# A change to a kernel

A Trainium2 kernel in raw Bass. Each change is traced through the code before it is run; then its result is given, and at the end why.

## The reference

~~~python
import numpy as np
import jax
import jax.numpy as jnp
def _softmax(x, axis=-1):
    return jax.nn.softmax(x, axis=axis)
def _gelu(x):
    return jax.nn.gelu(x, approximate=True)
def _silu(x):
    return jax.nn.silu(x)
def _sigmoid(x):
    return jax.nn.sigmoid(x)
def _layernorm(x, axis=-1, eps=1e-05):
    m = jnp.mean(x, axis=axis, keepdims=True)
    v = jnp.var(x, axis=axis, keepdims=True)
    return (x - m) / jnp.sqrt(v + eps)
def _scatter_add(tgt, idx, src, axis=0):
    return tgt.at[idx].add(src)
def _segment_sum(src, seg, n):
    return jax.ops.segment_sum(src, seg, n)
kernel_name = 'mk_adj_preln_d1_adj_r2_3937d6'
def setup_inputs(seed: int=0):
    np.random.seed(seed)
    _w = jnp.asarray
    def _rec_inputs():
        import jax
        import jax.numpy as jnp
        _gk = jax.random.key(seed)
        x = 7.22e-05 + 1 * jax.random.normal(jax.random.fold_in(_gk, 1), (8, 2048, 128), jnp.float32)
        _a = jax.random.bernoulli(jax.random.fold_in(_gk, 2), 0.000976562, (2048, 2048))
        _a = jnp.logical_or(_a, jnp.swapaxes(_a, -1, -2))
        _a = jnp.logical_or(_a, jnp.eye(2048, dtype=bool))
        _af = _a.astype(jnp.float32)
        _af = _af * jax.random.uniform(jax.random.fold_in(_gk, 3), (2048, 2048), jnp.float32, 0.05, 0.119748)
        adj = _af
        return (x, adj)
    x, adj = _rec_inputs()
    def _L0_gnn_setup():
        import jax, jax.numpy as jnp
        import numpy as np
        B, N, F_IN, F_OUT = (8, 2048, 128, 128)
        key = jax.random.key(seed)
        k1, k2, k3 = jax.random.split(key, 3)
        H = jax.random.normal(k1, (B, N, F_IN), dtype=jnp.float32)
        W = jax.random.normal(k2, (F_IN, F_OUT), dtype=jnp.float32) * (1.0 / np.sqrt(F_IN))
        A = jax.random.normal(k3, (N, N), dtype=jnp.float32) * (1.414 * np.sqrt(2.0 / (N + N)))
        return {'H': H, 'W': W, 'A': A}
    _L0_gnn_all = _L0_gnn_setup()
    _L0_gnn_in = {k: v for k, v in _L0_gnn_all.items() if k in ('W',)}
    del _L0_gnn_all
    return {'x': x, 'adj': adj, 'L0_gnn_W': _L0_gnn_in['W']}
def reference(x, adj, L0_gnn_W):
    import jax
    import jax.numpy as jnp
    def _L0_gnn_ref(H, W, A):
        import jax, jax.numpy as jnp
        import numpy as np
        B, N, F_IN, F_OUT = (8, 2048, 128, 128)
        HW = jnp.einsum('bnf,fo->bno', H, W)
        A_norm = jax.nn.relu((A + A.T) * 0.5)
        D = jnp.sum(A_norm, axis=1)
        D_safe = jnp.where(D > 0, D, 1.0)
        d_inv_sqrt = jnp.where(D > 0, D_safe ** (-0.5), 0.0)
        DAD = d_inv_sqrt[:, None] * A_norm * d_inv_sqrt[None, :]
        L_norm = jnp.eye(N, dtype=H.dtype) - DAD
        out = jnp.einsum('nm,bmo->bno', L_norm, HW)
        return jax.nn.relu(out)
    h = jnp.maximum(_layernorm(x, axis=-1), 0.0)
    x = x + _L0_gnn_ref(h, L0_gnn_W, adj)
    return x
_drawn_inputs = setup_inputs
def setup_inputs(seed=0):
    import zlib
    import numpy as np
    out = dict(_drawn_inputs(seed))
    spreads = {}
    factors = {}
    for name, (base, spread) in spreads.items():
        noise = np.random.default_rng([zlib.crc32(name.encode()), seed]).standard_normal(out[name].shape)
        drawn = base * np.exp(spread * noise) if base else spread * noise
        out[name] = jnp.asarray(drawn.astype(out[name].dtype))
    for name, factor in factors.items():
        out[name] = (out[name] * factor).astype(out[name].dtype)
    return out
~~~

## The kernel

This version passes the check below.

~~~python
from contextlib import ExitStack
import concourse.bass as bass
from concourse import mybir
from concourse.alu_op_type import AluOpType as ALU
F32 = mybir.dt.float32
F16 = mybir.dt.float16
U32 = mybir.dt.uint32
ACT = mybir.ActivationFunctionType
AX_X = mybir.AxisListType.X
P = 128
GRP = 4
WIDE = GRP * P
EPS = 1e-5
H_SCALE = 2.0 ** 10
W_SCALE = 2.0 ** 10
G_SCALE = 2.0 ** -18
DVE_MIRRORS = (3,)
LN_BATCH = 2
LN_SLOTS = 4
LN_OPS = 7
SPARES = 2
LEAD = 2
ACCS = 6
XN = 2
SUMS = 3
H_EARLY = 1
H_LEAD = 3
def gnn_layer(nc, x, adj, w, out):
    B, N, F = x.shape
    T = N // P
    G = T // GRP
    HALVES = B // GRP
    STAGES = HALVES * G
    TILES = STAGES * GRP
    STEPS = G * T
    assert (HALVES, F, w.shape[1]) == (2, P, P)
    steps = [(i, j) for j in range(G) for i in range(j + 1)]
    pairs = [s for s, (i, j) in enumerate(steps) if i < j]
    done = {}
    for s in range(len(steps)):
        left = [p for p in pairs if p < s and p not in done]
        done |= {p: s for p in left}
    mirrors_at = {s: [p for p in pairs if done[p] == s] for s in range(len(steps))}
    FRONT = len(steps)
    x_step = [1, 1, 2, 2, 3, 3, 4, 4, 5, 5, 6, 6, 7, 7, 9, 9]
    stat_slot = [s + 1 - FRONT for s in x_step[:14]] + [0, 0]
    h_slot = [max(0, u - H_LEAD) if u >= H_EARLY else -1 for u in range(T)]
    h_slot += [12 + 3 * k for k in range(T)]
    stat_slot += [h_slot[T + k - k % LN_BATCH] - 5 + k % LN_BATCH for k in range(T)]
    h_at, stat_at = {}, {}
    for u in range(HALVES * T):
        h_at.setdefault(h_slot[u], []).append(u)
        stat_at.setdefault(stat_slot[u], []).append(u)
    assert [u for slot in sorted(h_at) for u in h_at[slot]] == list(range(HALVES * T))
    assert [u for slot in sorted(stat_at) for u in stat_at[slot]] == list(range(HALVES * T))
    x_v = x.rearrange("(h b) (t p) f -> h t p b f", b=GRP, p=P)
    x_rows = x.rearrange("b (g i p) f -> b g p i f", i=GRP, p=P)
    out_rows = out.rearrange("b (g i p) f -> b g p i f", i=GRP, p=P)
    adj_v = adj.rearrange("(i k p) m -> i p k m", k=GRP, p=P)
    with ExitStack() as ctx:
        def sb(name, shape, dt=F32):
            return ctx.enter_context(nc.sbuf_tensor(name, shape, dt))
        def sem(name):
            return ctx.enter_context(nc.semaphore(name))
        S = sb("S", [P, T, N])
        L16 = S[:].bitcast(F16)
        hbuf = sb("hbuf", [P, HALVES * T, 2, WIDE], F16)
        spare = sb("spare", [P, SPARES, WIDE], F16)
        xn = sb("xn", [P, XN, WIDE])
        g16 = sb("g16", [P, 2, 2, WIDE], F16)
        res = sb("res", [P, 2, WIDE])
        sums = sb("sums", [P, SUMS, WIDE])
        dsv = sb("dsv", [P, 2, WIDE])
        ident = sb("ident", [P, P])
        w16 = sb("w16", [P, 2, P], F16)
        svec = sb("svec", [P, P])
        stats = sb("stats", [P, 2, GRP, 6])
        mv = sb("mv", [P, LN_SLOTS, GRP, 2])
        lnt = sb("lnt", [P, 2, 4, LN_BATCH * GRP])
        mhalf = sb("mhalf", [P, LN_BATCH * GRP])
        dsafe = sb("dsafe", [P, T])
        dpos = sb("dpos", [P, T])
        dneg = sb("dneg", [P, T])
        dminus = sb("dminus", [P, T])
        gmax = sb("gmax", [P, 4])
        ones, w_abs, w_raw, w_inv = (res[:, 0, i * P:(i + 1) * P] for i in range(4))
        w_sum, w_sb = (res[:, 1, i * P:(i + 1) * P] for i in range(2))
        deg = xn[:, 0, 0:4 * T].rearrange("p (i t) -> p i t", i=4)
        deg_part = xn[:, 1, 0:T * G].rearrange("p (t c) -> p t c", t=T)
        ps = ctx.enter_context(nc.psum_tensor("ps", [P, 8, WIDE], F32))
        def x_buf(u, b0=0, b1=GRP):
            home = hbuf[:, u + T if u < T else u].rearrange("p c w -> p (c w)").bitcast(F32)
            return home[:, b0 * P:b1 * P]
        def xn_buf(u, b0=0, b1=GRP):
            return x_buf(u, b0, b1) if u < T else xn[:, u % XN, b0 * P:b1 * P]
        def l_hi(t):
            if t < SPARES:
                return spare[:, t, :]
            g, mt = (t - SPARES) // T, (t - SPARES) % T
            return L16[:, mt, (2 * g + 1) * WIDE:(2 * g + 2) * WIDE]
        def l_lo(t):
            return L16[:, t % T, 2 * (t // T) * WIDE:(2 * (t // T) + 1) * WIDE]
        def s_piece(t):
            return S[:, t % T, (t // T) * WIDE:(t // T + 1) * WIDE]
        adj_in = [[sem(f"adj_in{i}_{j}") for j in range(G)] for i in range(G)]
        w_in = sem("w_in")
        x_in = [sem(f"x_in{u}") for u in range(T)]
        x2_in = [sem(f"x2_in{s}") for s in range(4)]
        sums_in = [sem(f"sums_in{s}") for s in range(SUMS)]
        out_done = [sem(f"out_done{s}") for s in range(SUMS)]
        ident_zero = sem("ident_zero")
        ident_ready = sem("ident_ready")
        w_chain = sem("w_chain")
        w_summed = sem("w_summed")
        a_turned = sem("a_turned")
        a_added = sem("a_added")
        s_ready = sem("s_ready")
        m_turned = sem("m_turned")
        m_taken_act = sem("m_taken_act")
        m_taken_dve = sem("m_taken_dve")
        deg_chain = sem("deg_chain")
        deg_safe = sem("deg_safe")
        deg_root = sem("deg_root")
        max_ready = sem("max_ready")
        max_turned = sem("max_turned")
        d_ready = sem("d_ready")
        stats_raw = sem("stats_raw")
        stats_ready = sem("stats_ready")
        ln_chain = sem("ln_chain")
        xn_ready = sem("xn_ready")
        h_hi_ready = sem("h_hi_ready")
        h_lo_ready = sem("h_lo_ready")
        s_diag = sem("s_diag")
        l_hi_ready = sem("l_hi_ready")
        l_lo_ready = sem("l_lo_ready")
        acc_done = sem("acc_done")
        g_hi_ready = sem("g_hi_ready")
        g_lo_ready = sem("g_lo_ready")
        prod_done = sem("prod_done")
        prod_taken = sem("prod_taken")
        dsv_ready = sem("dsv_ready")
        sum_ready = sem("sum_ready")
        def wait_x(eng, u):
            if u < T:
                eng.wait_ge(x_in[u], 16)
            else:
                eng.wait_ge(x2_in[u % 4], 16 * ((u - T) // 4 + 1))
        block = ctx.enter_context(nc.Block())
        @block.sync
        def _(sp):
            def load_x(u):
                done = x_in[u] if u < T else x2_in[u % 4]
                sp.dma_start(x_buf(u).rearrange("p (b f) -> p b f", b=GRP), x_v[u // T, u % T]).then_inc(done, 16)
            def load_sums(e):
                s, b = e // GRP, e % GRP
                sp.dma_start(sums[:, e % SUMS, :].rearrange("p (i f) -> p i f", i=GRP),
                             x_rows[GRP * (s // G) + b, s % G]).then_inc(sums_in[e % SUMS], 16)
            def store_sums(e):
                s, b = e // GRP, e % GRP
                sp.wait_ge(sum_ready, e + 1)
                sp.dma_start(out_rows[GRP * (s // G) + b, s % G],
                             sums[:, e % SUMS, :].rearrange("p (i f) -> p i f", i=GRP)).then_inc(out_done[e % SUMS], 16)
            def load_adj(i, j):
                sp.dma_start(S[:, GRP * i:GRP * (i + 1), j * WIDE:(j + 1) * WIDE],
                             adj_v[i][:, :, j * WIDE:(j + 1) * WIDE]).then_inc(adj_in[i][j], 16)
            sp.dma_start(w_raw, w).then_inc(w_in, 16)
            for s, (i, j) in enumerate(steps):
                load_adj(i, j)
                if i < j:
                    load_adj(j, i)
                for u in range(T):
                    if x_step[u] == s:
                        load_x(u)
            for e in range(SUMS):
                load_sums(e)
            for k in range(T):
                sp.wait_ge(h_hi_ready, k + 1)
                sp.wait_ge(h_lo_ready, k + 1)
                if k >= 4:
                    sp.wait_ge(x2_in[k % 4], 16 * (k // 4))
                load_x(T + k)
            for e in range(TILES):
                store_sums(e)
                if e + SUMS < TILES:
                    sp.wait_ge(out_done[e % SUMS], 16 * (e // SUMS + 1))
                    load_sums(e + SUMS)
            for s in range(SUMS):
                sp.wait_ge(out_done[s], 16 * ((TILES - 1 - s) // SUMS + 1))
        @block.gpsimd
        def _(pool):
            nc.gpsimd.memset(ident[:], 0.0).then_inc(ident_zero, 1)
            nc.gpsimd.memset(mhalf[:], -0.5).then_inc(ident_zero, 1)
            pool.wait_ge(ident_zero, 2)
            nc.gpsimd.affine_select(out=ident[:], in_=ident[:], compare_op=ALU.not_equal, fill=1.0, base=0,
                                    pattern=[[-1, P]], channel_multiplier=1).then_inc(ident_ready, 1)
            def normalise(first):
                k = first // LN_BATCH
                slot = first % LN_SLOTS
                neg_mean, v, y, t = (lnt[:, k % 2, i, :] for i in range(4))
                mean, var = (mv[:, slot:slot + LN_BATCH, :, i].rearrange("p u b -> p (u b)") for i in range(2))
                at = LN_OPS * k
                pool.wait_ge(stats_ready, first + LN_BATCH)
                nc.gpsimd.tensor_scalar(v, var, 1.0, EPS, ALU.mult, ALU.add).then_inc(ln_chain, 1)
                nc.gpsimd.tensor_scalar(neg_mean, mean, -1.0, 0.0, ALU.mult, ALU.add).then_inc(ln_chain, 1)
                pool.wait_ge(ln_chain, at + 1)
                nc.gpsimd.tensor_tensor(y, v, mhalf[:], ALU.pow).then_inc(ln_chain, 1)
                pool.wait_ge(ln_chain, at + 3)
                nc.gpsimd.tensor_tensor(t, v, y, ALU.mult).then_inc(ln_chain, 1)
                pool.wait_ge(ln_chain, at + 4)
                nc.gpsimd.tensor_tensor(t, t, y, ALU.mult).then_inc(ln_chain, 1)
                pool.wait_ge(ln_chain, at + 5)
                nc.gpsimd.tensor_scalar(t, t, -0.5 * H_SCALE, 1.5 * H_SCALE, ALU.mult, ALU.add).then_inc(ln_chain, 1)
                pool.wait_ge(ln_chain, at + 6)
                nc.gpsimd.tensor_tensor(y, y, t, ALU.mult).then_inc(ln_chain, 1)
                pool.wait_ge(ln_chain, at + 7)
                for u in range(first, first + LN_BATCH):
                    if u >= T + XN:
                        pool.wait_ge(h_lo_ready, u - XN + 1)
                    for b in range(GRP):
                        c = (u - first) * GRP + b
                        last = nc.gpsimd.tensor_scalar(xn_buf(u, b, b + 1), x_buf(u, b, b + 1), neg_mean[:, c:c + 1],
                                                       y[:, c:c + 1], ALU.add, ALU.mult)
                    last.then_inc(xn_ready, 1)
            def scale_rows(s):
                if s >= 2:
                    pool.wait_ge(prod_taken, GRP * (s - 1))
                g = s % G
                nc.gpsimd.tensor_tensor(
                    dsv[:, s % 2, :].rearrange("p (i f) -> p i f", i=GRP),
                    svec[:].unsqueeze(1).to_broadcast([P, GRP, P]),
                    dpos[:, GRP * g:GRP * (g + 1)].unsqueeze(2).to_broadcast([P, GRP, P]),
                    ALU.mult).then_inc(dsv_ready, 1)
            def add_x(e):
                pool.wait_ge(prod_taken, e + 1)
                pool.wait_ge(sums_in[e % SUMS], 16 * (e // SUMS + 1))
                nc.gpsimd.tensor_tensor(sums[:, e % SUMS, :], res[:, e % 2, :], sums[:, e % SUMS, :],
                                        ALU.add).then_inc(sum_ready, 1)
            for u in range(0, T, LN_BATCH):
                normalise(u)
            pool.wait_ge(d_ready, 2)
            for s in range(2):
                scale_rows(s)
            for tau in range(STEPS):
                for u in stat_at.get(tau - 1, []):
                    if u > T and u % LN_BATCH == LN_BATCH - 1:
                        normalise(u - LN_BATCH + 1)
                s = tau // T
                if s and 1 <= tau % T <= GRP:
                    add_x(GRP * (s - 1) + tau % T - 1)
                    if tau % T == GRP:
                        scale_rows(s + 1)
            for e in range(GRP * (G - 1), TILES):
                add_x(e)
                if e % GRP == GRP - 1 and G < e // GRP + 2 < STAGES:
                    scale_rows(e // GRP + 2)
        @block.scalar
        def _(act):
            act.wait_ge(ident_ready, 1)
            nc.scalar.activation(gmax[:, 3:4], ident[:, 0:1], ACT.Sqrt)
            def relu_s(s, k):
                i, j = steps[s]
                n = GRP * j + k
                act.wait_ge(a_added, GRP * s + k + 1)
                piece = S[:, n, i * WIDE:(i + 1) * WIDE]
                nc.scalar.activation(piece, piece, ACT.Relu, accum_out=deg_part[:, n, i:i + 1]).then_inc(s_ready, 1)
            def take_mirror(s, k):
                i, j = steps[s]
                r = GRP * i + k
                act.wait_ge(m_turned, GRP * pairs.index(s) + k + 1)
                nc.scalar.activation(S[:, r, j * WIDE:(j + 1) * WIDE], ps[:, 4 + k, :], ACT.Copy,
                                     accum_out=deg_part[:, r, j:j + 1]).then_inc(m_taken_act, 1)
            def split_h_hi(u):
                act.wait_ge(xn_ready, u + 1)
                nc.scalar.activation(hbuf[:, u, 0, :], xn_buf(u), ACT.Relu).then_inc(h_hi_ready, 1)
            def split_l_hi(t):
                if t >= SPARES:
                    act.wait_ge(l_lo_ready, t - SPARES + 1)
                g, mt = t // T, t % T
                if mt // GRP == g:
                    act.wait_ge(s_diag, mt + 1)
                nc.scalar.activation(l_hi(t), s_piece(t), ACT.Copy, scale=dneg[:, mt:mt + 1]).then_inc(l_hi_ready, 1)
            def split_g_hi(e):
                act.wait_ge(acc_done, e + 1)
                if e >= 2:
                    act.wait_ge(prod_done, e - 1)
                nc.scalar.activation(g16[:, e % 2, 0, :], ps[:, e % ACCS, :], ACT.Copy,
                                     scale=G_SCALE).then_inc(g_hi_ready, 1)
            for s in range(len(steps)):
                for k in range(GRP):
                    relu_s(s, k)
                    for p in mirrors_at[s]:
                        if k not in DVE_MIRRORS:
                            take_mirror(p, k)
                for u in h_at.get(s - FRONT, []):
                    split_h_hi(u)
            act.wait_ge(deg_safe, 1)
            nc.scalar.activation(deg[:, 1, :], dsafe[:], ACT.Sqrt).then_inc(deg_root, 1)
            act.wait_ge(d_ready, 1)
            for t in range(LEAD):
                split_l_hi(t)
            for tau in range(STEPS):
                s = tau // T
                if s and tau % T < GRP:
                    split_g_hi(GRP * (s - 1) + tau % T)
                if tau + LEAD < STEPS:
                    split_l_hi(tau + LEAD)
                for u in h_at.get(tau, []):
                    split_h_hi(u)
            for e in range(GRP * (G - 1), TILES):
                split_g_hi(e)
        @block.vector
        def _(dve):
            def statistics(u):
                wait_x(dve, u)
                if u >= LN_SLOTS:
                    dve.wait_ge(xn_ready, u - LN_SLOTS + 1)
                for b in range(GRP):
                    nc.vector.bn_stats(stats[:, u % 2, b, :], x_buf(u, b, b + 1)).then_inc(stats_raw, 1)
                for b in range(GRP):
                    dve.wait_ge(stats_raw, GRP * u + b + 1)
                    last = nc.vector.bn_aggr(mv[:, u % LN_SLOTS, b, :], stats[:, u % 2, b, :])
                last.then_inc(stats_ready, 1)
            def split_h_lo(u):
                dve.wait_ge(h_hi_ready, u + 1)
                nc.vector.scalar_tensor_tensor(hbuf[:, u, 1, :], xn_buf(u), 0.0, hbuf[:, u, 0, :], ALU.max,
                                               ALU.subtract).then_inc(h_lo_ready, 1)
            def add_transposed(s, k):
                i, j = steps[s]
                dve.wait_ge(a_turned, GRP * s + (k + 1 if i < j else GRP))
                piece = S[:, GRP * j + k, i * WIDE:(i + 1) * WIDE]
                nc.vector.tensor_tensor(piece, ps[:, k, :], piece, ALU.add).then_inc(a_added, 1)
            def take_mirror(s, k):
                i, j = steps[s]
                r = GRP * i + k
                dve.wait_ge(m_turned, GRP * pairs.index(s) + k + 1)
                nc.vector.tensor_scalar(S[:, r, j * WIDE:(j + 1) * WIDE], ps[:, 4 + k, :], 0.0, None, ALU.max, ALU.add,
                                        accum_out=deg_part[:, r, j:j + 1]).then_inc(m_taken_dve, 1)
            def take_diag(mt):
                d = S[:, mt, mt * P:(mt + 1) * P]
                nc.vector.scalar_tensor_tensor(d, ident[:], dminus[:, mt:mt + 1], d, ALU.mult, ALU.add).then_inc(s_diag, 1)
            def split_l_lo(t):
                dve.wait_ge(l_hi_ready, t + 1)
                nc.vector.scalar_tensor_tensor(l_lo(t), s_piece(t), dneg[:, t % T:t % T + 1], l_hi(t), ALU.mult,
                                               ALU.subtract).then_inc(l_lo_ready, 1)
            def split_g_lo(e):
                dve.wait_ge(g_hi_ready, e + 1)
                nc.vector.scalar_tensor_tensor(g16[:, e % 2, 1, :], ps[:, e % ACCS, :], G_SCALE, g16[:, e % 2, 0, :],
                                               ALU.mult, ALU.subtract).then_inc(g_lo_ready, 1)
            def take_product(e):
                dve.wait_ge(prod_done, e + 1)
                dve.wait_ge(dsv_ready, e // GRP + 1)
                if e >= 2:
                    dve.wait_ge(sum_ready, e - 1)
                nc.vector.scalar_tensor_tensor(res[:, e % 2, :], ps[:, 6 + e % 2, :], 0.0, dsv[:, e // GRP % 2, :],
                                               ALU.max, ALU.mult).then_inc(prod_taken, 1)
            nc.vector.memset(ones, 1.0).then_inc(w_chain, 1)
            dve.wait_ge(w_in, 16)
            nc.vector.scalar_tensor_tensor(w_abs, w_raw, -1.0, w_raw, ALU.mult, ALU.max).then_inc(w_chain, 1)
            dve.wait_ge(w_summed, 1)
            nc.vector.tensor_scalar(w_sum, ps[:, 6, 0:P], 1e-30, None, ALU.max).then_inc(w_chain, 1)
            dve.wait_ge(w_chain, 3)
            nc.vector.tensor_scalar(w_sum.bitcast(U32), w_sum.bitcast(U32), 0x7F800000, None,
                                    ALU.bitwise_and).then_inc(w_chain, 1)
            dve.wait_ge(w_chain, 4)
            nc.vector.reciprocal(w_inv, w_sum).then_inc(w_chain, 1)
            nc.vector.tensor_scalar(svec[:], w_sum, 1.0 / (H_SCALE * W_SCALE * G_SCALE), None, ALU.mult)
            dve.wait_ge(w_chain, 5)
            nc.vector.scalar_tensor_tensor(w_sb, w_raw, W_SCALE, w_inv, ALU.mult, ALU.mult).then_inc(w_chain, 1)
            dve.wait_ge(w_chain, 6)
            nc.vector.tensor_copy(w16[:, 0, :], w_sb).then_inc(w_chain, 1)
            dve.wait_ge(w_chain, 7)
            nc.vector.tensor_tensor(w16[:, 1, :], w_sb, w16[:, 0, :], ALU.subtract).then_inc(w_chain, 1)
            for s in range(len(steps)):
                for k in range(GRP):
                    add_transposed(s, k)
                for p in mirrors_at[s]:
                    for k in DVE_MIRRORS:
                        take_mirror(p, k)
                for u in stat_at.get(s - FRONT, []):
                    statistics(u)
                for u in h_at.get(s - FRONT, []):
                    split_h_lo(u)
            D, root, y, t = (deg[:, i, :] for i in range(4))
            top, scale, unscale = (gmax[:, i:i + 1] for i in range(3))
            dve.wait_ge(s_ready, GRP * len(steps))
            dve.wait_ge(m_taken_act, (GRP - len(DVE_MIRRORS)) * len(pairs))
            dve.wait_ge(m_taken_dve, len(DVE_MIRRORS) * len(pairs))
            nc.vector.reduce_sum(D, deg_part, AX_X).then_inc(deg_chain, 1)
            dve.wait_ge(deg_chain, 1)
            nc.vector.scalar_tensor_tensor(dsafe[:], D, 0.0, D, ALU.is_le, ALU.add).then_inc(deg_safe, 1)
            dve.wait_ge(deg_safe, 1)
            nc.vector.reduce_max(top, dsafe[:], AX_X).then_inc(max_ready, 1)
            nc.vector.tensor_scalar(dminus[:], dsafe[:], -1.0, None, ALU.mult).then_inc(deg_chain, 1)
            dve.wait_ge(deg_chain, 2)
            take_diag(0)
            dve.wait_ge(max_turned, 1)
            nc.vector.reduce_max(top, ps[:, 4, 0:P], AX_X).then_inc(deg_chain, 1)
            dve.wait_ge(deg_root, 1)
            nc.vector.reciprocal(y, root).then_inc(deg_chain, 1)
            dve.wait_ge(deg_chain, 3)
            nc.vector.tensor_scalar(unscale.bitcast(U32), top.bitcast(U32), 1, 0x7F800000, ALU.logical_shift_right,
                                    ALU.bitwise_and).then_inc(deg_chain, 1)
            dve.wait_ge(deg_chain, 4)
            nc.vector.tensor_tensor(t, dsafe[:], y, ALU.mult).then_inc(deg_chain, 1)
            dve.wait_ge(deg_chain, 5)
            nc.vector.reciprocal(scale, unscale).then_inc(deg_chain, 1)
            dve.wait_ge(deg_chain, 6)
            nc.vector.tensor_tensor(t, t, y, ALU.mult).then_inc(deg_chain, 1)
            dve.wait_ge(deg_chain, 8)
            nc.vector.tensor_scalar(t, t, -0.5, 1.5, ALU.mult, ALU.add).then_inc(deg_chain, 1)
            dve.wait_ge(deg_chain, 9)
            nc.vector.tensor_tensor(y, y, t, ALU.mult).then_inc(deg_chain, 1)
            dve.wait_ge(deg_chain, 10)
            nc.vector.tensor_scalar(dneg[:], y, scale, -2.0 ** (13 - 64), ALU.mult, ALU.mult).then_inc(d_ready, 1)
            nc.vector.tensor_scalar(dpos[:], y, unscale, 2.0 ** (64 - 13), ALU.mult, ALU.mult).then_inc(d_ready, 1)
            dve.wait_ge(d_ready, 1)
            for tau in range(STEPS):
                s = tau // T
                if tau == 0:
                    for t in range(LEAD):
                        take_diag(t + 1)
                        split_l_lo(t)
                if s and tau % T < GRP:
                    split_g_lo(GRP * (s - 1) + tau % T)
                if tau + LEAD < STEPS:
                    split_l_lo(tau + LEAD)
                if s and 1 <= tau % T <= GRP:
                    take_product(GRP * (s - 1) + tau % T - 1)
                for u in h_at.get(tau, []):
                    split_h_lo(u)
                if tau < T - LEAD - 1:
                    take_diag(tau + LEAD + 1)
                for u in stat_at.get(tau, []):
                    statistics(u)
            for e in range(GRP * (G - 1), TILES):
                split_g_lo(e)
                take_product(e)
        @block.tensor
        def _(pe):
            pe.wait_ge(w_chain, 2)
            nc.tensor.matmul(ps[:, 6, 0:P], ones, w_abs, start=True, stop=True).then_inc(w_summed, 1)
            pe.wait_ge(ident_ready, 1)
            def turn_adj(s, k):
                i, j = steps[s]
                n = GRP * j + k
                if s:
                    pe.wait_ge(a_added, GRP * (s - 1) + k + 1)
                for q in range(GRP):
                    last = nc.tensor.transpose(ps[:, k, q * P:(q + 1) * P], S[:, GRP * i + q, n * P:(n + 1) * P], ident[:])
                last.then_inc(a_turned, 1)
            def turn_mirror(s, k):
                i, j = steps[s]
                r, p = GRP * i + k, pairs.index(s)
                if p:
                    if k in DVE_MIRRORS:
                        pe.wait_ge(m_taken_dve, len(DVE_MIRRORS) * (p - 1) + DVE_MIRRORS.index(k) + 1)
                    else:
                        by_act = [q for q in range(GRP) if q not in DVE_MIRRORS]
                        pe.wait_ge(m_taken_act, len(by_act) * (p - 1) + by_act.index(k) + 1)
                for q in range(GRP):
                    last = nc.tensor.transpose(ps[:, 4 + k, q * P:(q + 1) * P], S[:, GRP * j + q, r * P:(r + 1) * P], ident[:])
                last.then_inc(m_turned, 1)
            for s, (i, j) in enumerate(steps):
                pe.wait_ge(adj_in[i][j], 16)
                if i < j:
                    pe.wait_ge(adj_in[j][i], 16)
                for k in range(GRP):
                    turn_adj(s, k)
                for p in mirrors_at[s]:
                    pe.wait_ge(s_ready, GRP * (p + 1))
                    for k in range(GRP):
                        turn_mirror(p, k)
            pe.wait_ge(max_ready, 1)
            nc.tensor.transpose(ps[:, 4, 0:P], gmax[:, 0:1].to_broadcast([P, P]), ident[:]).then_inc(max_turned, 1)
            def products(s, mt, blocks):
                half, g = s // G, s % G
                u, t = half * T + mt, g * T + mt
                for b in blocks:
                    e = GRP * s + b
                    if mt == 0 and e >= ACCS:
                        pe.wait_ge(g_lo_ready, e - ACCS + 1)
                    acc, cols = ps[:, e % ACCS, :], slice(b * P, (b + 1) * P)
                    nc.tensor.matmul(acc, hbuf[:, u, 0, cols], l_hi(t), start=(mt == 0), stop=False)
                    nc.tensor.matmul(acc, hbuf[:, u, 0, cols], l_lo(t), start=False, stop=False)
                    last = nc.tensor.matmul(acc, hbuf[:, u, 1, cols], l_hi(t), start=False, stop=(mt == T - 1))
                    if mt == T - 1:
                        last.then_inc(acc_done, 1)
            def multiply_w(e):
                pe.wait_ge(g_lo_ready, e + 1)
                if e == 0:
                    pe.wait_ge(w_chain, 8)
                if e >= 2:
                    pe.wait_ge(prod_taken, e - 1)
                for i in range(GRP):
                    acc, cols = ps[:, 6 + e % 2, i * P:(i + 1) * P], slice(i * P, (i + 1) * P)
                    nc.tensor.matmul(acc, g16[:, e % 2, 0, cols], w16[:, 0, :], start=True, stop=False)
                    nc.tensor.matmul(acc, g16[:, e % 2, 0, cols], w16[:, 1, :], start=False, stop=False)
                    last = nc.tensor.matmul(acc, g16[:, e % 2, 1, cols], w16[:, 0, :], start=False, stop=True)
                last.then_inc(prod_done, 1)
            for s in range(G):
                for mt in range(T - 2):
                    pe.wait_ge(l_lo_ready, s * T + mt + 1)
                    if s == 0:
                        pe.wait_ge(h_lo_ready, mt + 1)
                    if s and mt < 2:
                        products(s, mt, (0, 1))
                        if mt == 1:
                            multiply_w(GRP * (s - 1))
                            products(s, 0, (2, 3))
                            products(s, 1, (2, 3))
                            multiply_w(GRP * (s - 1) + 1)
                    else:
                        products(s, mt, range(GRP))
                        if s and mt < GRP:
                            multiply_w(GRP * (s - 1) + mt)
                pe.wait_ge(l_lo_ready, (s + 1) * T)
                if s == 0:
                    pe.wait_ge(h_lo_ready, T)
                for b in range(GRP):
                    products(s, T - 2, [b])
                    products(s, T - 1, [b])
            pe.wait_ge(h_lo_ready, HALVES * T)
            for s in range(G, STAGES):
                for b in range(GRP):
                    for mt in range(T):
                        products(s, mt, [b])
                        if s == G and b < 2 and mt % 6 == 5:
                            multiply_w(GRP * (G - 1) + 2 * b + mt // 6)
                        if (s > G or b == 3) and mt == 5:
                            multiply_w(GRP * s + b - 1)
                        if s == G and b == 2 and mt in (5, 11):
                            multiply_w(GRP * s + mt // 6)
            multiply_w(TILES - 1)
_INS = ["x", "adj", "L0_gnn_W"]
def kernel(**inputs):
    import numpy as _np
    import concourse.bacc as _bacc
    from concourse import mybir as _mybir
    from concourse.bass_utils import run_bass_kernel_spmd as _run
    nc = _bacc.Bacc("TRN2", target_bir_lowering=False, num_devices=1, dynamic_dma_scratch_size=1024)
    arrays, args = {}, []
    for name in _INS:
        a = _np.ascontiguousarray(inputs[name])
        arrays[f"in_{name}_dram"] = a
        args.append(nc.dram_tensor(f"in_{name}_dram", a.shape, _mybir.dt.from_np(a.dtype), kind="ExternalInput").ap())
    x = arrays["in_x_dram"]
    out = nc.dram_tensor("out_0_dram", x.shape, _mybir.dt.from_np(x.dtype), kind="ExternalOutput").ap()
    gnn_layer(nc, *args, out)
    r = _run(nc, [arrays], core_ids=[0])
    return r.results[0]["out_0_dram"]
~~~

## The check

Each version is built for the chip and then run in the instruction-level simulator with its race detector on. The run must end, and the outputs must be finite and agree with the reference within bounds. A version can fail by a data race, a semaphore race, a deadlock, NaN or inf, wrong values, a read of memory that it has not written, or a refusal by the build. The simulator fills memory that was never written with NaN and refuses most reads of bytes that still belong to an earlier tile. The race detector takes semaphore waits and drains, with what follows from them, as order. Queue order serves between TensorE's matmuls and transposes, except in the row-tile case below; on another engine it does not order a compute instruction's write after an earlier compute instruction's read, whatever the distance. It also counts as data races, when nothing orders them, two engines on one PSUM bank and 32-partition quadrant, reads included; two matmuls from different row tiles of one tiling mode into one bank and quadrant; and two Pool instructions in which different Q7 cores both read or both write the same 16 partitions, the cores being counted from each operand's start partition. A wait on an engine's compute instruction covers its earlier compute instructions. Most reads of SBUF or PSUM bytes last written under another tensor's name are refused, padding included.

## Change 1, to the kernel above

~~~diff
--- before.py
+++ after.py
@@ -19,21 +19,22 @@
 LN_SLOTS = 4
 LN_OPS = 7
 SPARES = 2
-LEAD = 2
+LEAD = 6
+PAIR = 2
+W_AT = (3, 5)
 ACCS = 6
 XN = 2
 SUMS = 3
-H_EARLY = 1
-H_LEAD = 3
 def gnn_layer(nc, x, adj, w, out):
     B, N, F = x.shape
     T = N // P
     G = T // GRP
-    HALVES = B // GRP
-    STAGES = HALVES * G
-    TILES = STAGES * GRP
+    QUARTERS = B // PAIR
+    UNITS = T // PAIR
+    STAGES = QUARTERS * G
+    TILES = STAGES * PAIR
     STEPS = G * T
-    assert (HALVES, F, w.shape[1]) == (2, P, P)
+    assert (QUARTERS, F, w.shape[1]) == (4, P, P)
     steps = [(i, j) for j in range(G) for i in range(j + 1)]
     pairs = [s for s, (i, j) in enumerate(steps) if i < j]
     done = {}
@@ -42,18 +43,18 @@
         done |= {p: s for p in left}
     mirrors_at = {s: [p for p in pairs if done[p] == s] for s in range(len(steps))}
     FRONT = len(steps)
-    x_step = [1, 1, 2, 2, 3, 3, 4, 4, 5, 5, 6, 6, 7, 7, 9, 9]
-    stat_slot = [s + 1 - FRONT for s in x_step[:14]] + [0, 0]
-    h_slot = [max(0, u - H_LEAD) if u >= H_EARLY else -1 for u in range(T)]
-    h_slot += [12 + 3 * k for k in range(T)]
-    stat_slot += [h_slot[T + k - k % LN_BATCH] - 5 + k % LN_BATCH for k in range(T)]
+    x_step = [1, 2, 3, 4, 5, 6, 9, 9]
+    stat_slot = [s + 1 - FRONT for s in x_step[:6]] + [0, 0]
+    h_slot = [-2, -1, 0, 0, 0, 2, 4, 6]
+    h_slot += [16 + 6 * k for k in range(UNITS)] + [68 + 6 * k for k in range(2 * UNITS)]
+    stat_slot += [h_slot[UNITS + k - k % LN_BATCH] - 8 + k % LN_BATCH for k in range(3 * UNITS)]
     h_at, stat_at = {}, {}
-    for u in range(HALVES * T):
+    for u in range(QUARTERS * UNITS):
         h_at.setdefault(h_slot[u], []).append(u)
         stat_at.setdefault(stat_slot[u], []).append(u)
-    assert [u for slot in sorted(h_at) for u in h_at[slot]] == list(range(HALVES * T))
-    assert [u for slot in sorted(stat_at) for u in stat_at[slot]] == list(range(HALVES * T))
-    x_v = x.rearrange("(h b) (t p) f -> h t p b f", b=GRP, p=P)
+    assert [u for slot in sorted(h_at) for u in h_at[slot]] == list(range(QUARTERS * UNITS))
+    assert [u for slot in sorted(stat_at) for u in stat_at[slot]] == list(range(QUARTERS * UNITS))
+    x_v = x.rearrange("(h b) (u i p) f -> h u i p b f", b=PAIR, i=PAIR, p=P)
     x_rows = x.rearrange("b (g i p) f -> b g p i f", i=GRP, p=P)
     out_rows = out.rearrange("b (g i p) f -> b g p i f", i=GRP, p=P)
     adj_v = adj.rearrange("(i k p) m -> i p k m", k=GRP, p=P)
@@ -64,7 +65,7 @@
             return ctx.enter_context(nc.semaphore(name))
         S = sb("S", [P, T, N])
         L16 = S[:].bitcast(F16)
-        hbuf = sb("hbuf", [P, HALVES * T, 2, WIDE], F16)
+        hbuf = sb("hbuf", [P, QUARTERS * UNITS, 2, WIDE], F16)
         spare = sb("spare", [P, SPARES, WIDE], F16)
         xn = sb("xn", [P, XN, WIDE])
         g16 = sb("g16", [P, 2, 2, WIDE], F16)
@@ -89,10 +90,10 @@
         deg_part = xn[:, 1, 0:T * G].rearrange("p (t c) -> p t c", t=T)
         ps = ctx.enter_context(nc.psum_tensor("ps", [P, 8, WIDE], F32))
         def x_buf(u, b0=0, b1=GRP):
-            home = hbuf[:, u + T if u < T else u].rearrange("p c w -> p (c w)").bitcast(F32)
+            home = hbuf[:, u + 2 * UNITS if u < 2 * UNITS else u].rearrange("p c w -> p (c w)").bitcast(F32)
             return home[:, b0 * P:b1 * P]
         def xn_buf(u, b0=0, b1=GRP):
-            return x_buf(u, b0, b1) if u < T else xn[:, u % XN, b0 * P:b1 * P]
+            return x_buf(u, b0, b1) if u < 2 * UNITS else xn[:, u % XN, b0 * P:b1 * P]
         def l_hi(t):
             if t < SPARES:
                 return spare[:, t, :]
@@ -104,7 +105,7 @@
             return S[:, t % T, (t // T) * WIDE:(t // T + 1) * WIDE]
         adj_in = [[sem(f"adj_in{i}_{j}") for j in range(G)] for i in range(G)]
         w_in = sem("w_in")
-        x_in = [sem(f"x_in{u}") for u in range(T)]
+        x_in = [sem(f"x_in{u}") for u in range(2 * UNITS)]
         x2_in = [sem(f"x2_in{s}") for s in range(4)]
         sums_in = [sem(f"sums_in{s}") for s in range(SUMS)]
         out_done = [sem(f"out_done{s}") for s in range(SUMS)]
@@ -141,24 +142,26 @@
         dsv_ready = sem("dsv_ready")
         sum_ready = sem("sum_ready")
         def wait_x(eng, u):
-            if u < T:
-                eng.wait_ge(x_in[u], 16)
+            if u < 2 * UNITS:
+                eng.wait_ge(x_in[u], 16 * PAIR)
             else:
-                eng.wait_ge(x2_in[u % 4], 16 * ((u - T) // 4 + 1))
+                eng.wait_ge(x2_in[u % 4], 16 * PAIR * ((u - 2 * UNITS) // 4 + 1))
         block = ctx.enter_context(nc.Block())
         @block.sync
         def _(sp):
             def load_x(u):
-                done = x_in[u] if u < T else x2_in[u % 4]
-                sp.dma_start(x_buf(u).rearrange("p (b f) -> p b f", b=GRP), x_v[u // T, u % T]).then_inc(done, 16)
+                done = x_in[u] if u < 2 * UNITS else x2_in[u % 4]
+                for i in range(PAIR):
+                    sp.dma_start(x_buf(u, PAIR * i, PAIR * (i + 1)).rearrange("p (b f) -> p b f", b=PAIR),
+                                 x_v[u // UNITS, u % UNITS, i]).then_inc(done, 16)
             def load_sums(e):
-                s, b = e // GRP, e % GRP
+                s, b = e // PAIR, e % PAIR
                 sp.dma_start(sums[:, e % SUMS, :].rearrange("p (i f) -> p i f", i=GRP),
-                             x_rows[GRP * (s // G) + b, s % G]).then_inc(sums_in[e % SUMS], 16)
+                             x_rows[PAIR * (s // G) + b, s % G]).then_inc(sums_in[e % SUMS], 16)
             def store_sums(e):
-                s, b = e // GRP, e % GRP
+                s, b = e // PAIR, e % PAIR
                 sp.wait_ge(sum_ready, e + 1)
-                sp.dma_start(out_rows[GRP * (s // G) + b, s % G],
+                sp.dma_start(out_rows[PAIR * (s // G) + b, s % G],
                              sums[:, e % SUMS, :].rearrange("p (i f) -> p i f", i=GRP)).then_inc(out_done[e % SUMS], 16)
             def load_adj(i, j):
                 sp.dma_start(S[:, GRP * i:GRP * (i + 1), j * WIDE:(j + 1) * WIDE],
@@ -168,17 +171,19 @@
                 load_adj(i, j)
                 if i < j:
                     load_adj(j, i)
-                for u in range(T):
+                for u in range(UNITS):
                     if x_step[u] == s:
                         load_x(u)
+            for u in range(UNITS, 2 * UNITS):
+                load_x(u)
             for e in range(SUMS):
                 load_sums(e)
-            for k in range(T):
+            for k in range(2 * UNITS):
                 sp.wait_ge(h_hi_ready, k + 1)
                 sp.wait_ge(h_lo_ready, k + 1)
                 if k >= 4:
-                    sp.wait_ge(x2_in[k % 4], 16 * (k // 4))
-                load_x(T + k)
+                    sp.wait_ge(x2_in[k % 4], 16 * PAIR * (k // 4))
+                load_x(2 * UNITS + k)
             for e in range(TILES):
                 store_sums(e)
                 if e + SUMS < TILES:
@@ -214,7 +219,7 @@
                 nc.gpsimd.tensor_tensor(y, y, t, ALU.mult).then_inc(ln_chain, 1)
                 pool.wait_ge(ln_chain, at + 7)
                 for u in range(first, first + LN_BATCH):
-                    if u >= T + XN:
+                    if u >= 2 * UNITS + XN:
                         pool.wait_ge(h_lo_ready, u - XN + 1)
                     for b in range(GRP):
                         c = (u - first) * GRP + b
@@ -223,7 +228,7 @@
                     last.then_inc(xn_ready, 1)
             def scale_rows(s):
                 if s >= 2:
-                    pool.wait_ge(prod_taken, GRP * (s - 1))
+                    pool.wait_ge(prod_taken, PAIR * (s - 1))
                 g = s % G
                 nc.gpsimd.tensor_tensor(
                     dsv[:, s % 2, :].rearrange("p (i f) -> p i f", i=GRP),
@@ -235,24 +240,22 @@
                 pool.wait_ge(sums_in[e % SUMS], 16 * (e // SUMS + 1))
                 nc.gpsimd.tensor_tensor(sums[:, e % SUMS, :], res[:, e % 2, :], sums[:, e % SUMS, :],
                                         ALU.add).then_inc(sum_ready, 1)
-            for u in range(0, T, LN_BATCH):
+            for u in range(0, UNITS, LN_BATCH):
                 normalise(u)
             pool.wait_ge(d_ready, 2)
             for s in range(2):
                 scale_rows(s)
-            for tau in range(STEPS):
+            for tau in range(T * STAGES):
                 for u in stat_at.get(tau - 1, []):
-                    if u > T and u % LN_BATCH == LN_BATCH - 1:
+                    if u > UNITS and u % LN_BATCH == LN_BATCH - 1:
                         normalise(u - LN_BATCH + 1)
                 s = tau // T
-                if s and 1 <= tau % T <= GRP:
-                    add_x(GRP * (s - 1) + tau % T - 1)
-                    if tau % T == GRP:
+                if s and tau % T in W_AT:
+                    add_x(PAIR * (s - 1) + W_AT.index(tau % T))
+                    if tau % T == W_AT[-1] and s + 1 < STAGES:
                         scale_rows(s + 1)
-            for e in range(GRP * (G - 1), TILES):
-                add_x(e)
-                if e % GRP == GRP - 1 and G < e // GRP + 2 < STAGES:
-                    scale_rows(e // GRP + 2)
+            for b in range(PAIR):
+                add_x(TILES - PAIR + b)
         @block.scalar
         def _(act):
             act.wait_ge(ident_ready, 1)
@@ -298,16 +301,16 @@
             act.wait_ge(d_ready, 1)
             for t in range(LEAD):
                 split_l_hi(t)
-            for tau in range(STEPS):
+            for tau in range(T * STAGES):
                 s = tau // T
-                if s and tau % T < GRP:
-                    split_g_hi(GRP * (s - 1) + tau % T)
+                if s and tau % T < PAIR:
+                    split_g_hi(PAIR * (s - 1) + tau % T)
                 if tau + LEAD < STEPS:
                     split_l_hi(tau + LEAD)
                 for u in h_at.get(tau, []):
                     split_h_hi(u)
-            for e in range(GRP * (G - 1), TILES):
-                split_g_hi(e)
+            for b in range(PAIR):
+                split_g_hi(TILES - PAIR + b)
         @block.vector
         def _(dve):
             def statistics(u):
@@ -348,10 +351,10 @@
                                                ALU.mult, ALU.subtract).then_inc(g_lo_ready, 1)
             def take_product(e):
                 dve.wait_ge(prod_done, e + 1)
-                dve.wait_ge(dsv_ready, e // GRP + 1)
+                dve.wait_ge(dsv_ready, e // PAIR + 1)
                 if e >= 2:
                     dve.wait_ge(sum_ready, e - 1)
-                nc.vector.scalar_tensor_tensor(res[:, e % 2, :], ps[:, 6 + e % 2, :], 0.0, dsv[:, e // GRP % 2, :],
+                nc.vector.scalar_tensor_tensor(res[:, e % 2, :], ps[:, 6 + e % 2, :], 0.0, dsv[:, e // PAIR % 2, :],
                                                ALU.max, ALU.mult).then_inc(prod_taken, 1)
             nc.vector.memset(ones, 1.0).then_inc(w_chain, 1)
             dve.wait_ge(w_in, 16)
@@ -414,27 +417,27 @@
             nc.vector.tensor_scalar(dneg[:], y, scale, -2.0 ** (13 - 64), ALU.mult, ALU.mult).then_inc(d_ready, 1)
             nc.vector.tensor_scalar(dpos[:], y, unscale, 2.0 ** (64 - 13), ALU.mult, ALU.mult).then_inc(d_ready, 1)
             dve.wait_ge(d_ready, 1)
-            for tau in range(STEPS):
+            for tau in range(T * STAGES):
                 s = tau // T
                 if tau == 0:
                     for t in range(LEAD):
                         take_diag(t + 1)
                         split_l_lo(t)
-                if s and tau % T < GRP:
-                    split_g_lo(GRP * (s - 1) + tau % T)
+                if s and tau % T < PAIR:
+                    split_g_lo(PAIR * (s - 1) + tau % T)
                 if tau + LEAD < STEPS:
                     split_l_lo(tau + LEAD)
-                if s and 1 <= tau % T <= GRP:
-                    take_product(GRP * (s - 1) + tau % T - 1)
+                if s and tau % T in W_AT:
+                    take_product(PAIR * (s - 1) + W_AT.index(tau % T))
                 for u in h_at.get(tau, []):
                     split_h_lo(u)
                 if tau < T - LEAD - 1:
                     take_diag(tau + LEAD + 1)
                 for u in stat_at.get(tau, []):
                     statistics(u)
-            for e in range(GRP * (G - 1), TILES):
-                split_g_lo(e)
-                take_product(e)
+            for b in range(PAIR):
+                split_g_lo(TILES - PAIR + b)
+                take_product(TILES - PAIR + b)
         @block.tensor
         def _(pe):
             pe.wait_ge(w_chain, 2)
@@ -473,16 +476,17 @@
             pe.wait_ge(max_ready, 1)
             nc.tensor.transpose(ps[:, 4, 0:P], gmax[:, 0:1].to_broadcast([P, P]), ident[:]).then_inc(max_turned, 1)
             def products(s, mt, blocks):
-                half, g = s // G, s % G
-                u, t = half * T + mt, g * T + mt
+                g = s % G
+                u, t = s // G * UNITS + mt // PAIR, g * T + mt
                 for b in blocks:
-                    e = GRP * s + b
+                    e = PAIR * s + b
                     if mt == 0 and e >= ACCS:
                         pe.wait_ge(g_lo_ready, e - ACCS + 1)
-                    acc, cols = ps[:, e % ACCS, :], slice(b * P, (b + 1) * P)
-                    nc.tensor.matmul(acc, hbuf[:, u, 0, cols], l_hi(t), start=(mt == 0), stop=False)
-                    nc.tensor.matmul(acc, hbuf[:, u, 0, cols], l_lo(t), start=False, stop=False)
-                    last = nc.tensor.matmul(acc, hbuf[:, u, 1, cols], l_hi(t), start=False, stop=(mt == T - 1))
+                    acc, at = ps[:, e % ACCS, :], (mt % PAIR * PAIR + b) * P
+                    h_hi, h_lo = (hbuf[:, u, i, at:at + P] for i in range(2))
+                    nc.tensor.matmul(acc, h_hi, l_hi(t), start=(mt == 0), stop=False)
+                    nc.tensor.matmul(acc, h_hi, l_lo(t), start=False, stop=False)
+                    last = nc.tensor.matmul(acc, h_lo, l_hi(t), start=False, stop=(mt == T - 1))
                     if mt == T - 1:
                         last.then_inc(acc_done, 1)
             def multiply_w(e):
@@ -497,39 +501,22 @@
                     nc.tensor.matmul(acc, g16[:, e % 2, 0, cols], w16[:, 1, :], start=False, stop=False)
                     last = nc.tensor.matmul(acc, g16[:, e % 2, 1, cols], w16[:, 0, :], start=False, stop=True)
                 last.then_inc(prod_done, 1)
-            for s in range(G):
-                for mt in range(T - 2):
-                    pe.wait_ge(l_lo_ready, s * T + mt + 1)
-                    if s == 0:
-                        pe.wait_ge(h_lo_ready, mt + 1)
-                    if s and mt < 2:
-                        products(s, mt, (0, 1))
-                        if mt == 1:
-                            multiply_w(GRP * (s - 1))
-                            products(s, 0, (2, 3))
-                            products(s, 1, (2, 3))
-                            multiply_w(GRP * (s - 1) + 1)
-                    else:
-                        products(s, mt, range(GRP))
-                        if s and mt < GRP:
-                            multiply_w(GRP * (s - 1) + mt)
-                pe.wait_ge(l_lo_ready, (s + 1) * T)
-                if s == 0:
-                    pe.wait_ge(h_lo_ready, T)
-                for b in range(GRP):
-                    products(s, T - 2, [b])
-                    products(s, T - 1, [b])
-            pe.wait_ge(h_lo_ready, HALVES * T)
-            for s in range(G, STAGES):
-                for b in range(GRP):
-                    for mt in range(T):
-                        products(s, mt, [b])
-                        if s == G and b < 2 and mt % 6 == 5:
-                            multiply_w(GRP * (G - 1) + 2 * b + mt // 6)
-                        if (s > G or b == 3) and mt == 5:
-                            multiply_w(GRP * s + b - 1)
-                        if s == G and b == 2 and mt in (5, 11):
-                            multiply_w(GRP * s + mt // 6)
+            for s in range(STAGES - 1):
+                for mt in range(T):
+                    if s < G:
+                        pe.wait_ge(l_lo_ready, s * T + mt + 1)
+                    if s % G == 0 and mt % PAIR == 0:
+                        pe.wait_ge(h_lo_ready, s // G * UNITS + mt // PAIR + 1)
+                    products(s, mt, range(PAIR))
+                    if s and mt in W_AT:
+                        multiply_w(PAIR * (s - 1) + W_AT.index(mt))
+            for b in range(PAIR):
+                for mt in range(T):
+                    products(STAGES - 1, mt, [b])
+                    if b == 0 and mt in W_AT:
+                        multiply_w(TILES - 2 * PAIR + W_AT.index(mt))
+                    if b == 1 and mt == W_AT[-1]:
+                        multiply_w(TILES - PAIR)
             multiply_w(TILES - 1)
 _INS = ["x", "adj", "L0_gnn_W"]
 def kernel(**inputs):
~~~

### Trace

1. The diff in order.
 - Constants: `LEAD` 2→6. New `PAIR = 2` and `W_AT = (3, 5)`. QUARTERS = 4, UNITS = 8, STAGES = 16, TILES = 32, STEPS = 64.
 - Schedules: `x_step`, `stat_slot`, `h_slot` now cover 32 units, each holding two row tiles of two batches.
 - `x_v`, `x_buf`, `xn_buf`, `hbuf` are re-indexed; `hbuf` keeps 32 slots.
 - `wait_x`/`load_x`: two DMAs per unit, thresholds times `PAIR`.
 - SP: units 8..15 load up front, then three `load_sums`, then a 16-trip reload loop, then the store loop.
 - Pool: `normalise`, `add_x`, `scale_rows` are placed over 256 taus.
 - ACT and DVE: `split_g_*` at tau%16 < 2, `take_product` at 3 and 5, with a two-tile tail.
 - PE: `products` on two tiles per stage, a new stage loop and a new last stage.

2. Slots. `h_slot` is -2,-1,0,0,0,2,4,6, then 16,22,...,58 for u = 8..15, then 68,...,158 for u = 16..31. `stat_slot` is -8..-3 for u = 0..5 and 0,0 for u = 6,7. For k = 0,1 it gives 8,9; k = 2,3: 20,21; k = 4,5: 32,33; k = 6,7 (u = 14,15): 44,45; k = 8: 60; the last pair is 144,145. Both lists ascend, so the asserts hold.

3. Are the x buffers overwritten too soon? Units 0..15 live in `hbuf` slots 16..31. Reload k writes slot 16+k after `h_hi_ready` and `h_lo_ready` reach k+1, and those cover the readers of x_buf(k). Unit DMAs 0 and 1 fill elements 0..255 and 256..511. `x_in` reaches 32 = 16 * PAIR only with both landed, as the Trainium skill's DMA page requires of a full count. A reuse of `x2_in[k % 4]` first waits 32 * (k // 4), so two units never share a partial count. Closed.

4. Does the matmul slice match? Columns are `(mt % PAIR * PAIR + b) * P`: mt = 0, b = 1 gives 128; mt = 1, b = 0 gives 256; mt = 15 uses unit 7 of its quarter. This is the (i, b, f) order that `load_x` writes.

5. Does `LEAD = 6` break the Laplacian slots? `split_l_hi(t)` writes the upper half of piece t-2 after `l_lo_ready >= t-1`. ACT at t = 5 waits for 4. DVE runs diag 1, lo 0, diag 2, lo 1 and so on up to diag 6, lo 5. In the loop `tau < 9` gives diags 7..15, so all sixteen are taken. ACT's `s_diag` wait for t = 3 is 4, met by diag 3. The two engines alternate without a cycle.

6. PSUM. Stage s uses banks 2s%6 and the next; a tile with e >= 6 waits `g_lo_ready >= e-5`, so both reads of the bank's earlier tile are over. `multiply_w` alternates banks 6 and 7 and waits `prod_taken >= e-1`. In the last stage it takes 28 and 29 at b = 0, 30 at b = 1, then 31. Each tile is multiplied once and in order. ACT's `split_g_hi(31)` waits `prod_done >= 30`, which `multiply_w(29)` meets.

7. `dsv`: `scale_rows(2)` at tau 21 waits `prod_taken >= 2`; `scale_rows(15)` comes at stage 14. `take_product(e)` waits `dsv_ready >= e // 2 + 1`. No overwrite.

8. Does the placement of `add_x` agree with SP's order? On Pool, `if s and tau % T in W_AT` gives add_x(0) at tau 19, add_x(1) at 21, add_x(2) at 35 and add_x(3) at 37. `add_x(3)` does `pool.wait_ge(sums_in[e % SUMS], 16 * (e // SUMS + 1))`, that is `sums_in[0] >= 32`. The first 16 come from `load_sums(0)`. The other 16 can only come from `load_sums(3)`, issued after `store_sums(0)` in SP's store loop.

9. What must SP pass first? `for k in range(2 * UNITS)` runs k = 0..15, waiting `h_hi_ready, k + 1` and `h_lo_ready, k + 1`. At k = 14 it needs `h_hi_ready >= 15`. ACT's `split_h_hi(14)` waits `xn_ready >= 15`, which comes from Pool's `normalise(14)`.

10. Where does `normalise(14)` stand in Pool's stream? The loop calls it when u = 15 is in `stat_at[tau - 1]`; its slot is 45, so tau = 46. `normalise(8)`, `(10)` and `(12)` come at 10, 22 and 34, leaving `xn_ready` at 14 when Pool reaches tau 37. There Pool halts on `sums_in[0] >= 32`.

11. Can another line break the ring? `load_sums` is called for e = 0, 1, 2 before the reload loop and nowhere else until the store loop. `normalise` before the tau loop covers only units 0..7. DVE and ACT cannot raise `xn_ready`. Pool waits at tau 37 for SP; SP at k = 14 waits for ACT; ACT waits at slot 52 for Pool's tau 46. The ring is Pool, SP, ACT, Pool, and timing plays no part in it.

12. Is that stop really reached, or does something else halt first? PE stage 0 needs `h_lo_ready` up to 8 (tau 6 on DVE) and `l_lo_ready` up to 16 (tau 9). Stage 1 and stage 2 need no new units. add_x(0..2) find sums loads 0..2 done. `take_product(3)` at tau 37 waits `sum_ready >= 2`, which is met. Everything proceeds to Pool's add_x(3).

13. Are there races before the hang? `xn[:, u % XN]` is first written by `normalise(16)`, after `d_ready >= 2`, which covers the reads of `deg` and `deg_part`. A `stats[:, u % 2]` overwrite is covered by the previous unit's `stats_raw` wait. `res` is first overwritten by `take_product(0)`, behind `prod_done`, behind `w_chain >= 8`. None is found.

14. Weighing: index maps, banks and buffer reuse close. The circular wait of steps 8 to 11 is met on every schedule, in stage 2 when the fourth tile is added. The run is expected to stop there without finishing.

Verdict before the run: it deadlocks (chance of passing: 3 in 100).

### Result

The version deadlocked.

~~~text
DeadlockException: Deadlock detected!
simulate(): machine quiescent with 56 timeline(s) still parked — deadlock:
  core 0 I-1102: parked on SemWait { wait: SyncWait { sync_type: semaphore, id: 162, ant_name: Some("xn_ready"), wait_mode: sem_ge_imm, wait_value: Some(15), wait_reg: None }, receive_overhead_ns: 8 }
  core 0 I-172: parked on SemWait { wait: SyncWait { sync_type: semaphore, id: 163, ant_name: Some("h_hi_ready"), wait_mode: sem_ge_imm, wait_value: Some(15), wait_reg: None }, receive_overhead_ns: 0 }
  core 0 I-1782: parked on SemWait { wait: SyncWait { sync_type: semaphore, id: 163, ant_name: Some("h_hi_ready"), wait_mode: sem_ge_imm, wait_value: Some(15), wait_reg: None }, receive_overhead_ns: 7 }
  core 0 I-3059: parked on SemWait { wait: SyncWait { sync_type: semaphore, id: 167, ant_name: Some("l_lo_ready"), wait_mode: sem_ge_imm, wait_value: Some(60), wait_reg: None }, receive_overhead_ns: 29 }
[cut]
~~~

## Trying a fix

Steps 8 to 11 found this ring. `xn_ready` 15 is the wait of `split_h_hi(14)`; the two `h_hi_ready` 15 waits fit SP's k = 14 and `split_h_lo(14)`. Pool's park is likely in the cut part. SP has to store and reload sums between x reloads.

~~~diff
--- before.py
+++ after.py
@@ -179,5 +179,14 @@
             for e in range(SUMS):
                 load_sums(e)
+            def turn_sums(e):
+                store_sums(e)
+                if e + SUMS < TILES:
+                    sp.wait_ge(out_done[e % SUMS], 16 * (e // SUMS + 1))
+                    load_sums(e + SUMS)
+            stored = 0
             for k in range(2 * UNITS):
+                while T * (stored // PAIR + 1) + W_AT[stored % PAIR] < h_slot[k]:
+                    turn_sums(stored)
+                    stored += 1
                 sp.wait_ge(h_hi_ready, k + 1)
                 sp.wait_ge(h_lo_ready, k + 1)
@@ -185,9 +194,6 @@
                     sp.wait_ge(x2_in[k % 4], 16 * PAIR * (k // 4))
                 load_x(2 * UNITS + k)
-            for e in range(TILES):
-                store_sums(e)
-                if e + SUMS < TILES:
-                    sp.wait_ge(out_done[e % SUMS], 16 * (e // SUMS + 1))
-                    load_sums(e + SUMS)
+            for e in range(stored, TILES):
+                turn_sums(e)
             for s in range(SUMS):
                 sp.wait_ge(out_done[s], 16 * ((TILES - 1 - s) // SUMS + 1))
~~~

SP now follows the slot order of the other engines: stores 0 and 1 precede reload 9, stores 2 and 3 reload 12, store 4 reload 14, store 5 reload 15. Thus `load_sums(3)` is issued before `add_x(3)` depends on it. Reloads still precede their statistics, the first at slot 60. Buffer waits and semaphore totals stay unchanged. The remaining risk is a fault in stages 4 to 15, which the stop kept from running; their counts close on paper. Chance of passing: 88 in 100.

The patched version passed the check.

The run confirms that the patched version ends with right values and no race the check counts; it was not run on a chip. This cures the fault. It gives up letting reloads 9 to 15 go out ahead of the stores placed before them. A shorter step in `h_slot` for units 8 to 15, which would bring `normalise(14)` ahead of `add_x(3)`, may be another place. The cause's "Pool's park is likely in the cut part" guesses at left-out lines.

## Why change 1 failed

The rule comes from the code: semaphore waits that form a cycle through in-order queues can never be met. The Trainium skill's page on hangs names unsatisfiable waits as a cause, so a chip would hang too.

In the kernel before the change, the 16 units that SP's reloads wait for (of 32) were all normalised before Pool's tau loop and split on ACT and DVE by tau 12, in stage 0, so those reloads never depended on `add_x`.

The trace in hindsight. The forecast before the run of change 1 was right, and steps 8 to 11 decided it. Step 12's question about an earlier halt is settled, since ACT reached slot 52 and PE reached stage 3. The race checks of step 13 and the bank checks of step 6 concern code that the patched version keeps. Step 1 is loose in saying that `x_step` covers 32 units: it has eight entries.

To carry over. When a change spreads a producer's work over a loop that also consumes loads, list what a load queue must wait for before the loads its consumer needs. Then check that no such wait depends on work queued behind that consumer.
